# A change to a kernel

A Trainium2 kernel in raw Bass. Each change is traced through the code before it is run; then its result is given, and at the end why.

## The inputs

From the reference program:

~~~python
kernel_name = 'mk_xattn_ffn_d1_seqx_r8_af38a8'
~~~

The reference program's inputs, by name, type and shape:

~~~text
x: float32 [16, 256, 128]
ctx_1024: float32 [16, 1601, 128]
L0_xattn_q_w: float32 [128, 128]
L0_xattn_q_b: float32 [128]
L0_xattn_k_w: float32 [128, 128]
L0_xattn_k_b: float32 [128]
L0_xattn_v_w: float32 [128, 128]
L0_xattn_v_b: float32 [128]
L0_xattn_o_w: float32 [128, 128]
L0_xattn_o_b: float32 [128]
L0_ffn_router_w: float32 [8, 128]
L0_ffn_w1: float32 [8, 128, 512]
L0_ffn_w2: float32 [8, 512, 128]
~~~

## The kernel

This version passes the check below. Parts that the changes do not touch are left out, as marked.

~~~python
from contextlib import ExitStack
import numpy as np
import concourse.bass as bass
from concourse import mybir
F32 = mybir.dt.float32
F32R = mybir.dt.float32r
BF16 = mybir.dt.bfloat16
I32 = mybir.dt.int32
U32 = mybir.dt.uint32
ALU = mybir.AluOpType
ACT = mybir.ActivationFunctionType
AX = mybir.AxisListType.X
P = 128
BATCHES = 16
TOKENS = 256
CONTEXT = 1601
DIM = 128
HEADS = 16
HD = DIM // HEADS
BLOCK = 64
TILES = TOKENS // P
GROUPS = HEADS // 4
UNITS = GROUPS * TILES
EXPERTS = 8
HIDDEN = 512
ALL = BATCHES * TOKENS
CAPACITY = int(1.25 * ALL * 2 / EXPERTS) + 1
QUEUE = 1344
INIT_P = 64
INIT_R = QUEUE // INIT_P
USED = 1284
ROW = DIM + 2
EPS = 1e-5
MASKED = -1e30
FAR = float(1 << 20)
PARTS = 3
PAIRS = 6
FLAG_ROW = PAIRS * HD
MAX_ROWS = FLAG_ROW + 1
CONST_ROWS = P - FLAG_ROW
MASK_ROW = 64
KEY_TILE = [0, 0, 1, 2]
CHUNKS = [512, 512, USED - 1024]
FC = HIDDEN // P
IDENT, COSQ, SINQ, COSK, SINK = 0, P, P + TOKENS, P + 2 * TOKENS, P + 3 * TOKENS
EXPERT = P + 4 * TOKENS
LIMIT = EXPERT + 8
START = LIMIT + 8
TOK = START + 8
CONSTS = TOK + 2
WQ, WQR, WK, WKR, WV, WO, WR = (n * DIM for n in range(7))
WEIGHTS = WR + EXPERTS
def build(nc, x, ctx_in, weights, col_bias, row_bias, consts, consts16, q_rows, k_rows, w1, w2, out):
    scr_q = nc.dram_tensor("q_scratch", [2, MASK_ROW, HEADS * TOKENS], BF16).ap()
    scr_k = nc.dram_tensor("k_scratch", [2, FLAG_ROW, HEADS * TOKENS], BF16).ap()
    scr_m = nc.dram_tensor("maxima_scratch", [2, 2, 2, 16 * P], BF16).ap()
    queues = nc.dram_tensor("queues", [EXPERTS * QUEUE, ROW], F32).ap()
    es = ExitStack()
    with es:
        def sb(name, shape, dt=F32):
            return es.enter_context(nc.sbuf_tensor(name, shape, dt))
        def two(name, shape, dt=F32):
            return [sb(f"{name}{n}", shape, dt) for n in range(2)]
        def sem(name):
            return es.enter_context(nc.semaphore(name))
        bank = [es.enter_context(nc.psum_tensor(f"bank{n}", [P, 512], F32)) for n in range(8)]
        cst = sb("cst", [P, CONSTS])
        cst16 = sb("cst16", [P, 3 * P], BF16)
        wts = sb("wts", [P, WEIGHTS])
        cbias = sb("cbias", [P, 5])
        rbias = sb("rbias", [P, DIM])
        ident = cst[:, IDENT:IDENT + P]
        ident16, earlier16, ones16 = (cst16[:, n * P:(n + 1) * P] for n in range(3))
        count = sb("count", [P, EXPERTS])
        tok = sb("tok", [P, TILES])
        half_neg = sb("half_neg", [P, TILES])
        xin = two("xin", [P, TILES, DIM])
        cin = two("cin", [P, TILES, DIM])
        xn1 = two("xn1", [P, TILES, DIM])
        stats1 = sb("stats1", [P, TILES, 6])
        mv1 = sb("mv1", [P, TILES, 2])
        var1 = sb("var1", [P, TILES])
        rstd1 = sb("rstd1", [P, TILES])
        xcT = two("xcT", [P, 2 * TOKENS])
        straight = sb("straight", [P, 2, TOKENS])
        turned = sb("turned", [P, 2, TOKENS])
        qk = sb("qk", [P, 2, TOKENS])
        rest = sb("rest", [P, 2, TOKENS])
        parts = sb("parts", [P, PARTS, 2, TOKENS], BF16)
        v_sb = two("v_sb", [P, 3, HEADS, 32])
        maxima = two("maxima", [P, HEADS, TILES])
        max_parts = two("max_parts", [P, 2, 8, TILES], BF16)
        maxT = two("maxT", [2 * 8 * TILES, P], BF16)
        probs = two("probs", [P, 512])
        csb = two("csb", [P, GROUPS, TOKENS])
        recip = two("recip", [P, HEADS])
        ctxn = sb("ctxn", [P, TILES, DIM])
        ctxT = sb("ctxT", [P, TOKENS])
        xres = two("xres", [P, TILES, DIM])
        x1 = two("x1", [P, TILES, DIM])
        stats2 = sb("stats2", [P, TILES, 6])
        mv2 = sb("mv2", [P, TILES, 2])
        var2 = sb("var2", [P, TILES])
        rstd2 = sb("rstd2", [P, TILES])
        rows = two("rows", [P, 2, TILES, ROW])
        base = two("base", [P, TILES, DIM])
# ... lines 107 to 111 left out
        top_index = sb("top_index", [P, TILES, 8], U32)
        chosen = sb("chosen", [P, 2, TILES, EXPERTS])
        both16 = sb("both16", [P, TILES, EXPERTS], BF16)
        place = sb("place", [P, TILES, EXPERTS])
        over = sb("over", [P, TILES, EXPERTS])
        place2 = sb("place2", [P, TILES, EXPERTS])
        picked = sb("picked", [P, 2, TILES, EXPERTS])
        index = two("index", [P, 2 * TILES], I32)
        mask_rows = sb("mask_rows", [P, 3, TOKENS], BF16)
        empty = sb("empty", [INIT_P, INIT_R, ROW])
        xs = two("xs", [P, 11, ROW])
        row_gate = two("row_gate", [P, 11])
        row_token = two("row_token", [P, 11], I32)
        w1raw = two("w1raw", [P, HIDDEN])
        w2raw = two("w2raw", [P, FC, DIM])
        w1p = two("w1p", [P, 2, HIDDEN], F32R)
        w2p = two("w2p", [P, 2, FC, DIM], F32R)
        xTp = two("xTp", [P, 2, 512], F32R)
        yT = two("yT", [P, 512])
        ys = two("ys", [P, 4, DIM])
        with ExitStack() as packs:
            def pack_buffers(name, shape):
                return [packs.enter_context(nc.sbuf_tensor(f"{name}{n}", shape, BF16)) for n in range(2)]
            q_pack = pack_buffers("q_pack", [P, HEADS, TOKENS])
            k_pack = pack_buffers("k_pack", [P, 2, HEADS, TOKENS])
        hid = two("hid", [P, FC, 512])
        hidp = two("hidp", [P, 2, FC, 512], F32R)
        S = {}
        for name in """consts_in masks_in pack_rows_in masks_made vbias_mm obias_s x_in c_in init_made init_out dump_out v_ones counted half_set
            stats1_s mv1_s var1_s rstd1_s xn1_s xt_mm xct_s q_mm k_mm roped_q roped_k qk_s part1 rest_s part2 part3
            scr_w packed0 packed1 a_mm max_s mparts mt_mm mt_s mscr_w m_packed0 m_packed1 v_mm v_s b_mm prob_s pv_mm csb_s
            ct_mm rec_s norm_s ctxt_mm ctxt_s y_mm xr_in xrb_s x1_s stats2_s mv2_s var2_s rstd2_s xn2_s
            rowcopy_s base_s tok_s base_out0 base_out1 xn2t_mm xn2t_s logit_mm top_s exp_gate gate_s both_s prefix_mm ranked
            router indexed past_dve past_pool past_sp scattered0 scattered1
            xs_in tags_s w_in w_hi w_lo xt2_mm xt_hi xt_lo up_mm silu_s h_hi h_lo down_mm yt_s yt_mm ys_s added0 added1 added2""".split():
            S[name] = sem(name)
        block = es.enter_context(nc.Block())
        def after(eng, name, per, batch, n=None):
            n = per if n is None else n
            if isinstance(batch, int):
                if batch >= BATCHES:
                    batch, n = BATCHES - 1, per
                if batch * per + n <= 0:
                    return
            eng.wait_ge(S[name], batch * per + n)
        def after_same(eng, name, per, par, pair, ahead):
            n = pair + (par + ahead) // 2
            if not isinstance(n, int) or n >= 0:
                eng.wait_ge(S[f"{name}{(par + ahead) % 2}"], n * per + per)
        CONST_LOADS = 5 * 16
        PACK_ROWS = 6 * 16
        ROUTER = 9
        def apart(eng, name):
            eng.sem_inc(S[name], 1)
        def on(batch):
            return not isinstance(batch, int) or 0 <= batch < BATCHES
        FIRST, LOOP, END, LAST = -4, 2, 10, 18
        def steps(eng, body):
            for k in range(FIRST, LOOP):
                body(k, k % 2, k // 2)
            with eng.Fori(0, (END - LOOP) // 2) as n:
                body(n * 2 + LOOP, 0, n + LOOP // 2)
                body(n * 2 + (LOOP + 1), 1, n + LOOP // 2)
            for k in range(END, LAST):
                body(k, k % 2, k // 2)
        EX_LOOP, EX_END = 1, 7
        def experts(eng, body):
            body(0, 0)
            with eng.Fori(0, (EX_END - EX_LOOP) // 2) as n:
                body(n * 2 + EX_LOOP, 1)
                body(n * 2 + (EX_LOOP + 1), 0)
            body(7, 1)
        NCH = len(CHUNKS)
        def chunk_done(eng, name, per, e, c, n=None):
            n = per if n is None else n
            v = (e * NCH + c) * per + n
            if isinstance(e, int) and v <= 0:
                return
            eng.wait_ge(S[name], v)
        def added_all(eng, e):
            for c in range(NCH):
                eng.wait_ge(S[f"added{c}"], e * (16 * len(tiles_of(c))))
        def tiles_of(c):
            return [(4 * c + t, t * P, min(P, CHUNKS[c] - t * P)) for t in range(-(-CHUNKS[c] // P))]
        @block.sync
        def _(sp):
            def load_x(j, par):
# ... lines 199 to 203 left out
                apart(sp, "past_sp")
                sp.dma_start(xin[par][:], x[j, :, :].rearrange("(t p) c -> p t c", p=P)).then_inc(S["x_in"], 16)
            def load_context(j, par):
                if not on(j):
                    return
                after(sp, "xt_mm", 1, j - 1)
                apart(sp, "past_sp")
                sp.dma_start(cin[par][:], ctx_in[j, 0:TOKENS, :].rearrange("(t p) c -> p t c", p=P)).then_inc(S["c_in"], 16)
            load_x(0, 0)
            load_context(0, 0)
            sp.dma_start(cst[:], consts).then_inc(S["consts_in"], 16)
            sp.dma_start(wts[:], weights).then_inc(S["consts_in"], 16)
            sp.dma_start(cbias[:], col_bias).then_inc(S["consts_in"], 16)
            sp.dma_start(rbias[:], row_bias.unsqueeze(0).to_broadcast([P, DIM])).then_inc(S["consts_in"], 16)
            sp.dma_start(cst16[:], consts16).then_inc(S["consts_in"], 16)
            sp.dma_start(mask_rows[MASK_ROW:P, 0, :], q_rows[MASK_ROW - FLAG_ROW:, :]).then_inc(S["masks_in"], 16)
            sp.dma_start(mask_rows[MASK_ROW:P, 1:3, :], k_rows[MASK_ROW - FLAG_ROW:, :, :]).then_inc(S["masks_in"], 16)
            load_x(1, 1)
            for n in range(2):
                sp.dma_start(scr_q[n, FLAG_ROW:MASK_ROW, :].rearrange("r (h t) -> r h t", h=HEADS),
                             q_rows[0:MASK_ROW - FLAG_ROW, :].unsqueeze(1).to_broadcast(
                                 [MASK_ROW - FLAG_ROW, HEADS, TOKENS])).then_inc(S["pack_rows_in"], 16)
                for v in range(2):
                    sp.dma_start(k_pack[n][FLAG_ROW:MASK_ROW, v, :, :],
                                 k_rows[0:MASK_ROW - FLAG_ROW, v, :].unsqueeze(1).to_broadcast(
                                     [MASK_ROW - FLAG_ROW, HEADS, TOKENS])).then_inc(S["pack_rows_in"], 16)
            def empty_queues(first, last):
                for e in range(first, last):
                    sp.dma_start(queues[e * QUEUE:(e + 1) * QUEUE, :].rearrange("(p r) c -> p r c", p=INIT_P),
                                 empty[:]).then_inc(S["init_out"], 16)
            load_context(1, 1)
            sp.wait_ge(S["init_made"], 2)
            sp.dma_start(out[ALL:ALL + QUEUE, :].rearrange("(p r) c -> p r c", p=INIT_P),
                         empty[:, :, 0:DIM]).then_inc(S["dump_out"], 16)
            empty_queues(0, 2)
            REST_OF_QUEUES = [(2, 4), (4, 6), (6, 7), (7, 8)]
            def parts_out(j, par, s):
                if not on(j):
                    return
                to = (scr_q, scr_k)[s][par, 0:FLAG_ROW, :].rearrange("(n d) (h t) -> (d h) n t", n=PAIRS, h=HEADS)
                if s == 0:
                    for half in range(2):
                        after(sp, f"packed{half}", 32, j - 2)
                        apart(sp, "past_sp")
                    after(sp, "part3", 1, j)
                    apart(sp, "past_sp")
                    for part, at, times in ((0, 0, 3), (1, 3, 2), (2, 5, 1)):
                        sp.dma_start(to[:, at:at + times, :],
                                     parts[:, part, 0, :].unsqueeze(1).to_broadcast([P, times, TOKENS])
                                     ).then_inc(S["scr_w"], 16)
                else:
                    for at, run in ((0, 3), (3, 2), (5, 1)):
                        sp.dma_start(to[:, at:at + run, :], parts[:, 0:run, 1, :]).then_inc(S["scr_w"], 16)
            def pack(j, par, half):
                if not on(j):
# ... lines 259 to 277 left out
            def maxima_in(j, par, half):
# ... lines 279 to 281 left out
                sp.dma_start(q_pack[par][MAX_ROWS:MAX_ROWS + 2, 8 * half:8 * half + 8, :].rearrange("p h t -> p (h t)"),
                             scr_m[par, half]).then_inc(S[f"m_packed{half}"], 16)
            def body(k, par, pair):
                other = 1 - par
                if isinstance(k, int) and k == -2:
                    sp.wait_ge(S["pack_rows_in"], PACK_ROWS)
                pack(k + 1, other, 1)
                maxima_out(k, par, 1)
                parts_out(k + 2, par, 0)
                maxima_in(k, par, 1)
                parts_out(k + 2, par, 1)
                if not (isinstance(k, int) and k == FIRST):
                    if not (isinstance(k, int) and k == FIRST + 1):
                        load_context(k + 4, par)
                    load_x(k + 5, other)
                maxima_out(k + 1, other, 0)
                pack(k + 2, par, 0)
                if on(k - 2):
                    after(sp, "base_s", 1, k - 2)
                    sp.dma_start(out[bass.ds((k - 2) * TOKENS, TOKENS), :].rearrange("(t p) c -> p t c", p=P),
                                 base[par][:]).then_inc(S[f"base_out{par}"], 16)
                maxima_in(k + 1, other, 0)
                if on(k):
                    after(sp, "x1_s", 1, k - 2)
                    apart(sp, "past_sp")
                    after(sp, "xrb_s", 1, k - 1)
                    apart(sp, "past_sp")
                    sp.dma_start(xres[par][:], x[k, :, :].rearrange("(t p) c -> p t c", p=P)).then_inc(S["xr_in"], 16)
                if isinstance(k, int) and -2 <= k < LOOP:
                    empty_queues(*REST_OF_QUEUES[k + 2])
            steps(sp, body)
            def load_expert(e, par):
                if isinstance(e, int) and e >= EXPERTS:
                    return
                if not isinstance(e, int) or e >= 2:
                    sp.wait_ge(S["tags_s"], (e - 1) * 4)
                    apart(sp, "past_sp")
                chunk_done(sp, "xt2_mm", 1, e - 1, 0)
                apart(sp, "past_sp")
                start = e * QUEUE
                sp.dma_start(xs[par][:, 0:10, :],
                             queues[bass.ds(start, 10 * P), :].rearrange("(p t) c -> p t c", t=10)).then_inc(S["xs_in"], 16)
                sp.dma_start(xs[par][0:USED - 10 * P, 10, :],
                             queues[bass.ds(start + 10 * P, USED - 10 * P), :]).then_inc(S["xs_in"], 16)
            def load_weights(e, par):
                if isinstance(e, int) and e >= EXPERTS:
                    return
                if not isinstance(e, int) or e >= 2:
                    sp.wait_ge(S["w_lo"], (e - 1) * 2)
                    apart(sp, "past_sp")
                if not isinstance(e, int) or e >= 1:
                    sp.wait_ge(S["w_hi"], e * 2)
                    apart(sp, "past_sp")
                sp.dma_start(w1raw[par][:], w1[e, :, :]).then_inc(S["w_in"], 16)
                sp.dma_start(w2raw[par][:], w2[e, :, :].rearrange("(c f) h -> f c h", f=P)).then_inc(S["w_in"], 16)
            load_weights(0, 0)
            for n in range(2):
                sp.wait_ge(S[f"scattered{n}"], BATCHES // 2 * 2 * TILES * 16)
            load_expert(0, 0)
            def body2(e, par):
                load_weights(e + 1, 1 - par)
                load_expert(e + 1, 1 - par)
            experts(sp, body2)
            sp.wait_ge(S["init_out"], 16 * EXPERTS)
            sp.wait_ge(S["dump_out"], 16)
            for n in range(2):
                sp.wait_ge(S[f"base_out{n}"], 16 * BATCHES // 2)
            added_all(sp, EXPERTS)
        @block.tensor
        def _(pe):
            def mm(o, l, r, start=True, stop=True):
                return nc.tensor.matmul(o, l, r, start=start, stop=stop)
            ab, bb, cb = bank[0:2], bank[2:4], bank[4]
            m0, m1, m2 = bank[5:8]
            def readers(k, *waits):
                for name, per, batch, n in (waits if isinstance(k, int) else waits[-1:]):
                    after(pe, name, per, batch, n)
            def in_turn(n, this, before):
                return before[n:] + this[:n]
# ... lines 361 to 454 left out
            def context_across(k, par, t):
                j = k - 1
                if on(j):
# ... lines 458 to 462 left out
                    last.then_inc(S["ct_mm"], 1)
            def body(k, par, pair):
                if isinstance(k, int) and k == -1:
                    pe.wait_ge(S["obias_s"], 1)
                for u in range(UNITS):
                    scores_by_key(k, par, u)
                    if u < UNITS - 1:
                        scores_by_query(k + 1, 1 - par, u + 1)
                    else:
                        if isinstance(k, int) and -2 <= k < 0:
                            pe.wait_ge(S["masks_made"], 3 * (k + 3))
                        scores_by_query(k + 2, par, 0)
                    if u == 0:
# ... lines 476 to 499 left out
                    if u == 5:
# ... lines 501 to 506 left out
                        if on(k - 2):
# ... lines 508 to 512 left out
                            mm(m0[:, 16:24], ones16, b[:, 0:8], True, False)
                            mm(m0[:, 16:24], ones16, b[:, 8:16], False, True).then_inc(S["prefix_mm"], 1)
                    if u == 6 and on(k - 1):
                        m2_read(k, 3)
# ... lines 517 to 522 left out
                    else:
                        weigh_values(k, par, u - 1)
            pe.wait_ge(S["consts_in"], CONST_LOADS)
            mm(cb[:, 0:DIM], cbias[:, 4:5].to_broadcast([P, P]), wts[:, WO:WO + DIM]).then_inc(S["vbias_mm"], 1)
            steps(pe, body)
            up, downs, xt, yt = bank[0:4], (bank[4], bank[7]), bank[5], bank[6]
            def rows_across(e, par, c):
                c0 = e * NCH + c
                if c == 0:
                    if isinstance(e, int) and e >= EXPERTS:
                        return
                    pe.wait_ge(S["xs_in"], e * 32 + 32)
                chunk_done(pe, "xt_hi", 1, e, c - 1)
                chunk_done(pe, "xt_lo", 1, e, c - 1)
                for t, col, n in tiles_of(c):
                    last = nc.tensor.transpose(xt[:, col:col + n], xs[par][0:n, t, 0:DIM], ident[0:n, 0:n])
                last.then_inc(S["xt2_mm"], 1)
            def hidden(e, par, c, sp_):
                n = CHUNKS[c]
                chunk_done(pe, "xt_lo", 1, e, c)
                if c == 0:
                    pe.wait_ge(S["w_lo"], 2 * e + 2)
                for f in range(FC):
                    chunk_done(pe, "h_hi", FC, e, c - 1, f + 1)
                    for i, (a, b) in enumerate(((0, 0), (1, 0), (0, 1))):
                        last = mm(up[f][:, 0:n], w1p[par][:, a, f * P:(f + 1) * P], xTp[sp_][:, b, 0:n], i == 0, i == 2)
                    last.then_inc(S["up_mm"], 1)
            def out_of_hidden(e, par, c, sp_):
                n = CHUNKS[c]
                down = downs[sp_]
                chunk_done(pe, "yt_s", 1, e, c - 2)
                for f in range(FC):
                    chunk_done(pe, "h_lo", FC, e, c, f + 1)
                    for i, (a, b) in enumerate(((0, 0), (1, 0), (0, 1))):
                        last = mm(down[:, 0:n], w2p[par][:, a, f, :], hidp[sp_][:, b, f, 0:n],
                                  f == 0 and i == 0, f == FC - 1 and i == 2)
                last.then_inc(S["down_mm"], 1)
            def results_across(e, c, sp_):
                chunk_done(pe, "yt_s", 1, e, c)
                chunk_done(pe, "ys_s", 1, e, c - 1)
                for t, col, n in tiles_of(c):
                    last = nc.tensor.transpose(yt[0:n, (col // P) * DIM:(col // P + 1) * DIM], yT[sp_][:, col:col + n], ident)
                last.then_inc(S["yt_mm"], 1)
            def body2(e, par):
                first = isinstance(e, int) and e == 0
                for c in range(NCH):
                    s = (e_par(par) + c) % 2
                    hidden(e, par, c, s)
                    if c < NCH - 1:
                        rows_across(e, par, c + 1)
                    else:
                        rows_across(e + 1, 1 - par, 0)
                    if c >= 1:
                        out_of_hidden(e, par, c - 1, 1 - s)
                    elif not first:
                        out_of_hidden(e - 1, 1 - par, NCH - 1, 1 - s)
                    if c >= 2:
                        results_across(e, c - 2, s)
                    elif not first:
                        results_across(e - 1, c + 1, s)
            def e_par(par):
                return par * NCH
# ... lines 585 to 613 left out
            def body(k, par, pair):
                copy_maxima(k, 1)
                exponentials(k, par, 0)
                if isinstance(k, int) and k == -1:
                    act.wait_ge(S["v_ones"], 4)
                if on(k + 1):
                    after(act, "v_mm", 1, k + 1)
                    after(act, "pv_mm", UNITS, k - 1)
                    nc.scalar.copy(v_sb[1 - par][:, :, :, 0:HD],
                                   m0[:, 0:3 * P].rearrange("p (a h c) -> p a h c", a=3, c=HD)).then_inc(S["v_s"], 1)
                copy_sums(k - 1, 1 - par, 1)
                exponentials(k, par, 1)
                if on(k + 3):
                    after(act, "xt_mm", 1, k + 3)
                    after(act, "v_mm", 1, k + 1)
                    nc.scalar.copy(xcT[1 - par][:], m1[:]).then_inc(S["xct_s"], 1)
                exponentials(k, par, 2)
                if on(k - 2):
                    after(act, "xn2t_mm", 1, k - 2)
                    after(act, "logit_mm", 1, k - 3)
                    nc.scalar.copy(xn2T[:], m2[:, 0:TOKENS]).then_inc(S["xn2t_s"], 1)
                if on(k - 2):
                    after(act, "xn2_s", 2, k - 2)
                    nc.scalar.copy(rows[par][:, 1, :, 0:DIM], rows[par][:, 0, :, 0:DIM]).then_inc(S["rowcopy_s"], 1)
                exponentials(k, par, 3)
                copy_maxima(k + 1, 0)
                exponentials(k, par, 4)
                copy_sums(k, par, 0)
                if on(k - 2):
                    after(act, "top_s", 1, k - 2)
                    nc.scalar.activation(ediff[:], diff[:], ACT.Exp).then_inc(S["exp_gate"], 1)
                exponentials(k, par, 5)
                if on(k - 1):
                    after(act, "ctxt_mm", 1, k - 1)
                    after(act, "y_mm", 1, k - 2)
                    nc.scalar.copy(ctxT[:], m1[:, 0:TOKENS]).then_inc(S["ctxt_s"], 1)
                exponentials(k, par, 6)
                if on(k + 3):
                    after(act, "qk_s", 1, k + 3)
                    after(act, "scr_w", 96, k + 2)
                    nc.scalar.copy(parts[:, 0, :, :], qk[:]).then_inc(S["part1"], 1)
                exponentials(k, par, 7)
                if on(k + 3):
                    after(act, "rest_s", 1, k + 3)
                    nc.scalar.copy(parts[:, 1, :, :], rest[:]).then_inc(S["part2"], 1)
# ... lines 659 to 679 left out
            def body2(e, par):
                first = isinstance(e, int) and e == 0
                for c in range(NCH):
                    s = (par * NCH + c) % 2
                    for f in range(FC):
                        if f == 2:
                            if c < NCH - 1:
                                split_rows(e, c + 1, 1 - s)
                            else:
                                split_rows(e + 1, 0, 1 - s)
                        chunk_done(act, "up_mm", FC, e, c, f + 1)
                        chunk_done(act, "h_lo", FC, e, c - 2, f + 1)
                        nc.scalar.activation(hid[s][:, f, 0:CHUNKS[c]], up[f][:, 0:CHUNKS[c]], ACT.Silu
                                             ).then_inc(S["silu_s"], 1)
                        if f == 0:
                            chunk_done(act, "down_mm", 1, e, c - 2)
                        nc.scalar.activation(hidp[s][:, 0, f, 0:CHUNKS[c]], up[f][:, 0:CHUNKS[c]], ACT.Silu
                                             ).then_inc(S["h_hi"], 1)
                    if c >= 1:
                        copy_results(e, c - 1, 1 - s)
                    elif not first:
                        copy_results(e - 1, NCH - 1, 1 - s)
                    if c == 0:
                        split_weights(e + 1, 1 - par)
# ... lines 704 to 706 left out
        def _(dve):
# ... lines 708 to 757 left out
            def norm2(k, par, n):
# ... lines 759 to 773 left out
                else:
                    after(dve, "mv2_s", 2, j)
                    after(dve, "rstd2_s", 1, j - 1)
                    v.tensor_scalar(var2[:], mv2[:, :, 1], EPS, None, ALU.add).then_inc(S["var2_s"], 1)
            def normalise_result(k, par, pair, t):
                j = k - 2
                if not on(j):
# ... lines 781 to 785 left out
                v.tensor_scalar(rows[par][:, 0, t, 0:DIM], x1[par][:, t, :], mv2[:, t, 0:1], rstd2[:, t:t + 1],
                                ALU.subtract, ALU.mult).then_inc(S["xn2_s"], 1)
            def context(k):
                j = k - 1
# ... lines 790 to 803 left out
            def rope(k, name, mms, m, which, c0, b0, i):
# ... lines 805 to 809 left out
                v.scalar_tensor_tensor((straight, turned)[i][:, which, :], m[:, i * TOKENS:(i + 1) * TOKENS],
                                       cbias[:, b0 + i:b0 + i + 1], cst[:, c0 + i * TOKENS:c0 + (i + 1) * TOKENS],
                                       ALU.add, ALU.mult).then_inc(S[name], 1)
            def route(k, par, n):
                j = k - 2
                if not on(j):
                    return
                def done(ins):
                    ins.then_inc(S["router"], 1)
                def need(count):
                    after(dve, "router", ROUTER, j, count)
# ... lines 821 to 840 left out
                elif n == 3:
                    need(3)
                    after(dve, "prefix_mm", 1, j - 1)
                    v.tensor_tensor(both16[:], chosen[:, 0, :, :], chosen[:, 1, :, :], ALU.add).then_inc(S["both_s"], 1)
                elif n == 4:
                    after(dve, "prefix_mm", 1, j)
                    dve.wait_ge(S["counted"], 1)
                    after(dve, "ranked", 1, j - 1)
                    done(v.tensor_tensor(place[:], m0[:, 0:16].rearrange("p (t e) -> p t e", t=TILES),
# ... lines 850 to 853 left out
                    done(v.tensor_tensor(over[:], place[:], cst[:, LIMIT:LIMIT + 8].unsqueeze(1).to_broadcast(
                        [P, TILES, EXPERTS]), ALU.is_ge))
                    v.tensor_tensor(count[:], count[:], m0[:, 16:24], ALU.add).then_inc(S["ranked"], 1)
                elif n == 5:
                    need(6)
# ... lines 859 to 861 left out
                elif n == 6:
# ... lines 863 to 866 left out
                    v.tensor_copy(rows[par][:, 0, :, DIM], gate[:, 1, :]).then_inc(S["gate_s"], 1)
                    v.tensor_tensor(rows[par][:, 1, :, DIM], gate[:, 1, :], ediff[:], ALU.mult).then_inc(S["gate_s"], 1)
                else:
                    need(9)
# ... lines 871 to 873 left out
            def masks(n):
                if n == 0:
                    dve.wait_ge(S["masks_in"], 32)
                for dst, src in ((q_pack[n], 0), (k_pack[n][:, 0], 1), (k_pack[n][:, 1], 2)):
                    v.tensor_copy(dst[MASK_ROW:P], mask_rows[MASK_ROW:P, src, :].unsqueeze(1).to_broadcast(
                        [P - MASK_ROW, HEADS, TOKENS])).then_inc(S["masks_made"], 1)
            def start():
                dve.wait_ge(S["vbias_mm"], 1)
                v.tensor_tensor(rbias[:], rbias[:], cb[:, 0:DIM], ALU.add).then_inc(S["obias_s"], 1)
            def body(k, par, pair):
                other = 1 - par
                maximum(k + 1, other, 1)
# ... lines 886 to 931 left out
            def rest_of_rows(e, c, s):
# ... lines 933 to 935 left out
                v.tensor_tensor(xTp[s][:, 1, 0:CHUNKS[c]], xt[:, 0:CHUNKS[c]], xTp[s][:, 0, 0:CHUNKS[c]].bitcast(F32),
                                ALU.subtract).then_inc(S["xt_lo"], 1)
            def rest_of_weights(e, par):
                if isinstance(e, int) and e >= EXPERTS:
                    return
                dve.wait_ge(S["w_hi"], 2 * e + 2)
                v.tensor_tensor(w1p[par][:, 1, :], w1raw[par][:], w1p[par][:, 0, :].bitcast(F32), ALU.subtract
                                ).then_inc(S["w_lo"], 1)
                v.tensor_tensor(w2p[par][:, 1, :, :], w2raw[par][:], w2p[par][:, 0, :, :].bitcast(F32), ALU.subtract
                                ).then_inc(S["w_lo"], 1)
            def weigh_results(e, par, c, s):
                chunk_done(dve, "yt_mm", 1, e, c)
                if isinstance(e, int) or c == 0:
                    dve.wait_ge(S["tags_s"], 4 * e + 4)
                back, since = (c - 2) % NCH, e if c >= 2 else e - 1
                if not isinstance(e, int) or since >= 0:
                    each = 16 * len(tiles_of(back))
                    dve.wait_ge(S[f"added{back}"], since * each + each)
                full = [t for t in tiles_of(c) if t[2] == P]
                part = [t for t in tiles_of(c) if t[2] < P]
                t0, m = full[0][0], len(full)
                ins = v.tensor_tensor(ys[s][:, 0:m, :], yt[:, 0:m * DIM].rearrange("p (t c) -> p t c", c=DIM),
                                      row_gate[par][:, t0:t0 + m].unsqueeze(2).to_broadcast([P, m, DIM]), ALU.mult)
                for t, col, n in part:
                    i = col // P
                    ins = v.tensor_tensor(ys[s][0:n, i, :], yt[0:n, i * DIM:(i + 1) * DIM],
                                          row_gate[par][0:n, t:t + 1].to_broadcast([n, DIM]), ALU.mult)
                ins.then_inc(S["ys_s"], 1)
            rest_of_weights(0, 0)
            rest_of_rows(0, 0, 0)
            def body2(e, par):
                first = isinstance(e, int) and e == 0
                for c in range(NCH):
                    s = (par * NCH + c) % 2
                    for f in range(FC):
                        if f == 2:
                            if c < NCH - 1:
                                rest_of_rows(e, c + 1, 1 - s)
                            else:
                                rest_of_rows(e + 1, 0, 1 - s)
                        chunk_done(dve, "silu_s", FC, e, c, f + 1)
                        chunk_done(dve, "h_hi", FC, e, c, f + 1)
                        v.tensor_tensor(hidp[s][:, 1, f, 0:CHUNKS[c]], hid[s][:, f, 0:CHUNKS[c]],
                                        hidp[s][:, 0, f, 0:CHUNKS[c]].bitcast(F32), ALU.subtract
                                        ).then_inc(S["h_lo"], 1)
                    if c >= 2:
                        weigh_results(e, par, c - 2, s)
                    elif not first:
                        weigh_results(e - 1, 1 - par, c + 1, s)
                    if c == 0:
                        rest_of_weights(e + 1, 1 - par)
            experts(dve, body2)
            e = EXPERTS - 1
            s = (NCH * EXPERTS - 1) % 2
            weigh_results(e, e % 2, NCH - 2, 1 - s)
            weigh_results(e, e % 2, NCH - 1, s)
        @block.gpsimd
        def _(pool):
            g = nc.gpsimd
            g.memset(half_neg[:], -0.5).then_inc(S["half_set"], 1)
            g.memset(empty[:], 0.0).then_inc(S["init_made"], 1)
            pool.wait_ge(S["init_made"], 1)
            g.iota(empty[:, :, DIM + 1].bitcast(I32), pattern=[[1, INIT_R]], base=ALL, channel_multiplier=INIT_R
                   ).then_inc(S["init_made"], 1)
            pool.wait_ge(S["half_set"], 1)
            def rows_out(k, par):
                j = k - 2
                if not on(j):
                    return
                pool.wait_ge(S["init_out"], 16 * EXPERTS)
                after(pool, "gate_s", 3, j)
                after(pool, "rowcopy_s", 1, j)
                after(pool, "tok_s", 2, j)
                apart(pool, "past_pool")
                for n in range(2 * TILES):
                    g.indirect_dma_start(queues, bass.IndirectOffsetOnAxis(ap=index[par][:, n:n + 1], axis=0),
                                         rows[par][:, n // TILES, n % TILES, :], None,
                                         bounds_check=EXPERTS * QUEUE - 1, oob_is_err=False).then_inc(S[f"scattered{par}"], 16)
            def start():
                for n in range(2):
                    g.memset(v_sb[n][:], 0.0).then_inc(S["v_ones"], 1)
                pool.wait_ge(S["v_ones"], 2)
                for n in range(2):
                    g.memset(v_sb[n][:, :, :, HD:2 * HD], 1.0).then_inc(S["v_ones"], 1)
                pool.wait_ge(S["consts_in"], CONST_LOADS)
                g.tensor_copy(count[:], cst[:, START:START + 8]).then_inc(S["counted"], 1)
                g.tensor_copy(tok[:], cst[:, TOK:TOK + 2]).then_inc(S["half_set"], 1)
                pool.wait_ge(S["half_set"], 2)
            def body(k, par, pair):
                if on(k - 2):
                    j = k - 2
                    after(pool, "xn2_s", 2, j)
                    apart(pool, "past_pool")
                    g.tensor_tensor(base[par][:], x1[par][:], rows[par][:, 0, :, 0:DIM], ALU.add).then_inc(S["base_s"], 1)
                    after(pool, "tok_s", 2, j - 1)
                    apart(pool, "past_pool")
                    g.tensor_copy(rows[par][:, :, :, DIM + 1].bitcast(I32),
                                  tok[:].unsqueeze(1).to_broadcast([P, 2, TILES])).then_inc(S["tok_s"], 1)
                    after(pool, "tok_s", 2, j, 1)
                    apart(pool, "past_pool")
                    g.tensor_scalar(tok[:], tok[:], float(TOKENS), None, ALU.add).then_inc(S["tok_s"], 1)
                if on(k + 4):
                    after(pool, "var1_s", 1, k + 4)
                    after(pool, "xn1_s", 2, k + 3)
                    g.tensor_tensor(rstd1[:], var1[:], half_neg[:], ALU.pow).then_inc(S["rstd1_s"], 1)
                if on(k - 1):
                    after(pool, "xr_in", 16, k - 1)
                    pool.wait_ge(S["obias_s"], 1)
                    g.tensor_tensor(xres[1 - par][:], xres[1 - par][:],
                                    rbias[:].unsqueeze(1).to_broadcast([P, TILES, DIM]), ALU.add
                                    ).then_inc(S["xrb_s"], 1)
                if isinstance(k, int) and k == FIRST:
                    start()
                if on(k + 3):
                    after(pool, "roped_q", 2, k + 3)
                    after(pool, "roped_k", 2, k + 3)
                    after(pool, "part1", 1, k + 2)
                    after(pool, "rest_s", 1, k + 2)
                    g.tensor_tensor(qk[:], straight[:], turned[:], ALU.add).then_inc(S["qk_s"], 1)
                    after(pool, "part1", 1, k + 3)
                    after(pool, "part2", 1, k + 2)
                    g.tensor_tensor(rest[:], qk[:], parts[:, 0, :, :], ALU.subtract).then_inc(S["rest_s"], 1)
                if on(k + 3):
                    after(pool, "part2", 1, k + 3)
                    g.tensor_tensor(parts[:, 2, :, :], rest[:], parts[:, 1, :, :], ALU.subtract).then_inc(S["part3"], 1)
                if on(k - 1):
                    after(pool, "var2_s", 1, k - 1)
                    after(pool, "xn2_s", 2, k - 2)
                    g.tensor_tensor(rstd2[:], var2[:], half_neg[:], ALU.pow).then_inc(S["rstd2_s"], 1)
                rows_out(k, par)
            steps(pool, body)
            for n in range(2):
                pool.wait_ge(S[f"base_out{n}"], 16 * BATCHES // 2)
            pool.wait_ge(S["dump_out"], 16)
            def body2(e, par):
                pool.wait_ge(S["xs_in"], e * 32 + 32)
                if not isinstance(e, int) or e > 0:
                    added_all(pool, e - 1)
                apart(pool, "past_pool")
                for n, a, b in ((P, 0, 10), (USED - 10 * P, 10, 11)):
                    g.tensor_copy(row_gate[par][0:n, a:b], xs[par][0:n, a:b, DIM]).then_inc(S["tags_s"], 1)
                    g.tensor_copy(row_token[par][0:n, a:b], xs[par][0:n, a:b, DIM + 1].bitcast(I32)
                                  ).then_inc(S["tags_s"], 1)
                for c in range(NCH):
                    s = (par * NCH + c) % 2
                    chunk_done(pool, "ys_s", 1, e, c)
                    if c == 0:
                        pool.wait_ge(S["tags_s"], 4 * e + 4)
                    if c == 0 and (not isinstance(e, int) or e > 0):
                        added_all(pool, e)
                    apart(pool, "past_pool")
                    for t, col, n in tiles_of(c):
                        g.indirect_dma_start(out, bass.IndirectOffsetOnAxis(
                            ap=row_token[par][0:n, t:t + 1], axis=0),
                            ys[s][0:n, col // P, :], None, compute_op=ALU.add).then_inc(S[f"added{c}"], 16)
            experts(pool, body2)
            added_all(pool, EXPERTS)
def shape_constants():
    f = np.float32
    c = np.zeros((P, CONSTS), f)
    c[:, IDENT:IDENT + P] = np.eye(P, dtype=f)
    half = HD // 2
    freqs = (f(1.0) / f(10000.0) ** (np.arange(half, dtype=f) / f(half))).astype(f)
    ang = np.arange(TOKENS, dtype=f)[None, :] * freqs[(np.arange(P) // HEADS) % half][:, None]
    cos, sin = np.cos(ang).astype(f), np.sin(ang).astype(f)
    sin = np.where((np.arange(P) // HEADS < half)[:, None], -sin, sin)
    scale = f(HD ** -0.5)
    c[:, COSQ:COSQ + TOKENS], c[:, SINQ:SINQ + TOKENS] = cos * scale, sin * scale
    c[:, COSK:COSK + TOKENS], c[:, SINK:SINK + TOKENS] = cos, sin
    e = np.arange(EXPERTS)
    c[:, EXPERT:EXPERT + 8] = e
    c[:, LIMIT:LIMIT + 8] = e * QUEUE + CAPACITY
    c[:, START:START + 8] = e * QUEUE
    c[:, TOK:TOK + 2] = np.arange(P)[:, None] + np.arange(TILES) * P
    c16 = np.zeros((P, 3 * P), f)
    c16[:, 0:P] = np.eye(P)
    c16[:, P:2 * P] = np.triu(np.ones((P, P)), 1)
    c16[:, 2 * P:] = 1
    t = np.arange(TOKENS)
    q = np.zeros((CONST_ROWS, TOKENS), f)
    q[0] = t < BLOCK
    q[MASK_ROW - FLAG_ROW:] = (t % BLOCK)[None, :] == np.arange(BLOCK)[:, None]
    k = np.zeros((CONST_ROWS, 2, TOKENS), f)
    k[0] = np.where(t // BLOCK == 1, MASKED, 0)
    k[1:3] = 1
    j, r = np.arange(BLOCK)[:, None], (t % BLOCK)[None, :]
    for odd in range(2):
        under = (t // BLOCK % 2 == odd)[None, :]
        k[MASK_ROW - FLAG_ROW:, odd] = np.where(np.where(under, r <= j, r >= j), 0, MASKED)
    b = mybir.dt.np(BF16)
    return c, c16.astype(b), q.astype(b), k.astype(b)
def kernel(x, ctx_1024, L0_xattn_q_w, L0_xattn_q_b, L0_xattn_k_w, L0_xattn_k_b, L0_xattn_v_w, L0_xattn_v_b,
# ... lines 1128 to 1149 left out
    ins = [nc.dram_tensor(n, a.shape, mybir.dt.from_np(a.dtype), kind="ExternalInput").ap() for n, a in arrays.items()]
    out = nc.dram_tensor("out", [ALL + QUEUE, DIM], F32, kind="ExternalOutput").ap()
# ... lines 1152 to 1155 left out
~~~

## The check

Each version is built for the chip and then run in the instruction-level simulator with its race detector on. The run must end, and the outputs must be finite and agree with the reference within bounds. A version can fail by a data race, a semaphore race, a deadlock, NaN or inf, wrong values, a read of memory that it has not written, or a refusal by the build. The simulator fills memory that was never written with NaN and refuses most reads of bytes that still belong to an earlier tile.

## Change 1, to the kernel above

~~~diff
--- before.py
+++ after.py
@@ -48,6 +48,10 @@
 START = LIMIT + 8
 TOK = START + 8
 CONSTS = TOK + 2
+PAIR_ROWS = 2 * ALL + QUEUE
+RUN = ALL // P
+SHARES = 8
+SHARE = RUN // SHARES
 WQ, WQR, WK, WKR, WV, WO, WR = (n * DIM for n in range(7))
 WEIGHTS = WR + EXPERTS
 def build(nc, x, ctx_in, weights, col_bias, row_bias, consts, consts16, q_rows, k_rows, w1, w2, out):
@@ -55,6 +59,7 @@
     scr_k = nc.dram_tensor("k_scratch", [2, FLAG_ROW, HEADS * TOKENS], BF16).ap()
     scr_m = nc.dram_tensor("maxima_scratch", [2, 2, 2, 16 * P], BF16).ap()
     queues = nc.dram_tensor("queues", [EXPERTS * QUEUE, ROW], F32).ap()
+    pairs = nc.dram_tensor("pairs", [PAIR_ROWS, DIM], F32).ap()
     es = ExitStack()
     with es:
         def sb(name, shape, dt=F32):
@@ -72,27 +77,15 @@
         ident = cst[:, IDENT:IDENT + P]
         ident16, earlier16, ones16 = (cst16[:, n * P:(n + 1) * P] for n in range(3))
         count = sb("count", [P, EXPERTS])
-        tok = sb("tok", [P, TILES])
+        tok = sb("tok", [P, 2, TILES])
         half_neg = sb("half_neg", [P, TILES])
-        xin = two("xin", [P, TILES, DIM])
-        cin = two("cin", [P, TILES, DIM])
-        xn1 = two("xn1", [P, TILES, DIM])
         stats1 = sb("stats1", [P, TILES, 6])
         mv1 = sb("mv1", [P, TILES, 2])
         var1 = sb("var1", [P, TILES])
         rstd1 = sb("rstd1", [P, TILES])
-        xcT = two("xcT", [P, 2 * TOKENS])
-        straight = sb("straight", [P, 2, TOKENS])
-        turned = sb("turned", [P, 2, TOKENS])
-        qk = sb("qk", [P, 2, TOKENS])
-        rest = sb("rest", [P, 2, TOKENS])
-        parts = sb("parts", [P, PARTS, 2, TOKENS], BF16)
-        v_sb = two("v_sb", [P, 3, HEADS, 32])
         maxima = two("maxima", [P, HEADS, TILES])
         max_parts = two("max_parts", [P, 2, 8, TILES], BF16)
         maxT = two("maxT", [2 * 8 * TILES, P], BF16)
-        probs = two("probs", [P, 512])
-        csb = two("csb", [P, GROUPS, TOKENS])
         recip = two("recip", [P, HEADS])
         ctxn = sb("ctxn", [P, TILES, DIM])
         ctxT = sb("ctxT", [P, TOKENS])
@@ -118,7 +111,6 @@
         picked = sb("picked", [P, 2, TILES, EXPERTS])
         index = two("index", [P, 2 * TILES], I32)
         mask_rows = sb("mask_rows", [P, 3, TOKENS], BF16)
-        empty = sb("empty", [INIT_P, INIT_R, ROW])
         xs = two("xs", [P, 11, ROW])
         row_gate = two("row_gate", [P, 11])
         row_token = two("row_token", [P, 11], I32)
@@ -129,21 +121,40 @@
         xTp = two("xTp", [P, 2, 512], F32R)
         yT = two("yT", [P, 512])
         ys = two("ys", [P, 4, DIM])
-        with ExitStack() as packs:
-            def pack_buffers(name, shape):
-                return [packs.enter_context(nc.sbuf_tensor(f"{name}{n}", shape, BF16)) for n in range(2)]
-            q_pack = pack_buffers("q_pack", [P, HEADS, TOKENS])
-            k_pack = pack_buffers("k_pack", [P, 2, HEADS, TOKENS])
+        with ExitStack() as attention:
+            def early(name, shape, dt=F32):
+                return attention.enter_context(nc.sbuf_tensor(name, shape, dt))
+            def early_two(name, shape, dt=F32):
+                return [early(f"{name}{n}", shape, dt) for n in range(2)]
+            q_pack = early_two("q_pack", [P, HEADS, TOKENS], BF16)
+            k_pack = early_two("k_pack", [P, 2, HEADS, TOKENS], BF16)
+            v_sb = early_two("v_sb", [P, 3, HEADS, 32])
+            csb = early_two("csb", [P, GROUPS, TOKENS])
+            probs = early_two("probs", [P, 512])
+            xcT = early_two("xcT", [P, 2 * TOKENS])
+            straight = early("straight", [P, 2, TOKENS])
+            turned = early("turned", [P, 2, TOKENS])
+            qk = early("qk", [P, 2, TOKENS])
+            rest = early("rest", [P, 2, TOKENS])
+            parts = early("parts", [P, PARTS, 2, TOKENS], BF16)
+            xin = early_two("xin", [P, TILES, DIM])
+            cin = early_two("cin", [P, TILES, DIM])
+            xn1 = early_two("xn1", [P, TILES, DIM])
+            empty = early("empty", [INIT_P, INIT_R, ROW])
+            zeros = early("zeros", [P, 4 * DIM])
         hid = two("hid", [P, FC, 512])
         hidp = two("hidp", [P, 2, FC, 512], F32R)
+        total = sb("total", [P, RUN, DIM])
+        pair = [sb(f"pair{n}", [P, SHARE, 2, DIM]) for n in range(SHARES)]
         S = {}
-        for name in """consts_in masks_in pack_rows_in masks_made vbias_mm obias_s x_in c_in init_made init_out dump_out v_ones counted half_set
+        for name in """consts_in masks_in pack_rows_in masks_made vbias_mm obias_s x_in c_in init_made init_out zeros_made pairs_clear v_ones counted half_set
             stats1_s mv1_s var1_s rstd1_s xn1_s xt_mm xct_s q_mm k_mm roped_q roped_k qk_s part1 rest_s part2 part3
             scr_w packed0 packed1 a_mm max_s mparts mt_mm mt_s mscr_w m_packed0 m_packed1 v_mm v_s b_mm prob_s pv_mm csb_s
             ct_mm rec_s norm_s ctxt_mm ctxt_s y_mm xr_in xrb_s x1_s stats2_s mv2_s var2_s rstd2_s xn2_s
             rowcopy_s base_s tok_s base_out0 base_out1 xn2t_mm xn2t_s logit_mm top_s exp_gate gate_s both_s prefix_mm ranked
             router indexed past_dve past_pool past_sp scattered0 scattered1
-            xs_in tags_s w_in w_hi w_lo xt2_mm xt_hi xt_lo up_mm silu_s h_hi h_lo down_mm yt_s yt_mm ys_s added0 added1 added2""".split():
+            xs_in tags_s w_in w_hi w_lo xt2_mm xt_hi xt_lo up_mm silu_s h_hi h_lo down_mm yt_s yt_mm ys_s added0 added1 added2
+            total_in pair_in0 pair_in1 pair_in2 pair_in3 pair_in4 pair_in5 pair_in6 pair_in7 first_s total_s out_done""".split():
             S[name] = sem(name)
         block = es.enter_context(nc.Block())
         def after(eng, name, per, batch, n=None):
@@ -233,10 +244,12 @@
                                  empty[:]).then_inc(S["init_out"], 16)
             load_context(1, 1)
             sp.wait_ge(S["init_made"], 2)
-            sp.dma_start(out[ALL:ALL + QUEUE, :].rearrange("(p r) c -> p r c", p=INIT_P),
-                         empty[:, :, 0:DIM]).then_inc(S["dump_out"], 16)
             empty_queues(0, 2)
             REST_OF_QUEUES = [(2, 4), (4, 6), (6, 7), (7, 8)]
+            def clear_pairs(n):
+                sp.dma_start(pairs[0:2 * ALL, :].rearrange("(p n r) c -> p n (r c)", p=P, n=4)[:, n, :]
+                             .rearrange("p (r c) -> p r c", c=4 * DIM),
+                             zeros[:].unsqueeze(1).to_broadcast([P, 4, 4 * DIM])).then_inc(S["pairs_clear"], 16)
             def parts_out(j, par, s):
                 if not on(j):
                     return
@@ -309,6 +322,10 @@
                     sp.dma_start(xres[par][:], x[k, :, :].rearrange("(t p) c -> p t c", p=P)).then_inc(S["xr_in"], 16)
                 if isinstance(k, int) and -2 <= k < LOOP:
                     empty_queues(*REST_OF_QUEUES[k + 2])
+                if isinstance(k, int) and LAST - 4 <= k:
+                    if k == LAST - 4:
+                        sp.wait_ge(S["zeros_made"], 1)
+                    clear_pairs(k - (LAST - 4))
             steps(sp, body)
             def load_expert(e, par):
                 if isinstance(e, int) and e >= EXPERTS:
@@ -341,12 +358,23 @@
             def body2(e, par):
                 load_weights(e + 1, 1 - par)
                 load_expert(e + 1, 1 - par)
+                if isinstance(e, int) and e == 0:
+                    for n in range(2):
+                        sp.wait_ge(S[f"base_out{n}"], 16 * BATCHES // 2)
+                    sp.dma_start(total[:], out[0:ALL, :].rearrange("(p r) c -> p r c", p=P)).then_inc(S["total_in"], 16)
             experts(sp, body2)
             sp.wait_ge(S["init_out"], 16 * EXPERTS)
-            sp.wait_ge(S["dump_out"], 16)
-            for n in range(2):
-                sp.wait_ge(S[f"base_out{n}"], 16 * BATCHES // 2)
+            sp.wait_ge(S["pairs_clear"], 16 * 4)
             added_all(sp, EXPERTS)
+            both = pairs[0:2 * ALL, :].rearrange("(p r w) c -> p r w c", p=P, w=2)
+            for n in range(SHARES):
+                sp.dma_start(pair[n][:], both[:, n * SHARE:(n + 1) * SHARE, :, :]).then_inc(S[f"pair_in{n}"], 16)
+            sp.wait_ge(S["total_in"], 16)
+            for n in range(SHARES):
+                sp.wait_ge(S["total_s"], n + 1)
+                sp.dma_start(out[0:ALL, :].rearrange("(p r) c -> p r c", p=P)[:, n * SHARE:(n + 1) * SHARE, :],
+                             total[:, n * SHARE:(n + 1) * SHARE, :]).then_inc(S["out_done"], 16)
+            sp.wait_ge(S["out_done"], 16 * SHARES)
         @block.tensor
         def _(pe):
             def mm(o, l, r, start=True, stop=True):
@@ -989,14 +1017,22 @@
             s = (NCH * EXPERTS - 1) % 2
             weigh_results(e, e % 2, NCH - 2, 1 - s)
             weigh_results(e, e % 2, NCH - 1, s)
+            dve.wait_ge(S["total_in"], 16)
+            for n in range(SHARES):
+                here = total[:, n * SHARE:(n + 1) * SHARE, :]
+                dve.wait_ge(S[f"pair_in{n}"], 16)
+                v.tensor_tensor(here, here, pair[n][:, :, 0, :], ALU.add).then_inc(S["first_s"], 1)
+                dve.wait_ge(S["first_s"], n + 1)
+                v.tensor_tensor(here, here, pair[n][:, :, 1, :], ALU.add).then_inc(S["total_s"], 1)
         @block.gpsimd
         def _(pool):
             g = nc.gpsimd
             g.memset(half_neg[:], -0.5).then_inc(S["half_set"], 1)
             g.memset(empty[:], 0.0).then_inc(S["init_made"], 1)
             pool.wait_ge(S["init_made"], 1)
-            g.iota(empty[:, :, DIM + 1].bitcast(I32), pattern=[[1, INIT_R]], base=ALL, channel_multiplier=INIT_R
+            g.iota(empty[:, :, DIM + 1].bitcast(I32), pattern=[[1, INIT_R]], base=2 * ALL, channel_multiplier=INIT_R
                    ).then_inc(S["init_made"], 1)
+            g.memset(zeros[:], 0.0).then_inc(S["zeros_made"], 1)
             pool.wait_ge(S["half_set"], 1)
             def rows_out(k, par):
                 j = k - 2
@@ -1019,8 +1055,10 @@
                     g.memset(v_sb[n][:, :, :, HD:2 * HD], 1.0).then_inc(S["v_ones"], 1)
                 pool.wait_ge(S["consts_in"], CONST_LOADS)
                 g.tensor_copy(count[:], cst[:, START:START + 8]).then_inc(S["counted"], 1)
-                g.tensor_copy(tok[:], cst[:, TOK:TOK + 2]).then_inc(S["half_set"], 1)
-                pool.wait_ge(S["half_set"], 2)
+                for choice in range(2):
+                    g.tensor_scalar(tok[:, choice, :], cst[:, TOK:TOK + 2], 2.0, float(choice), ALU.mult, ALU.add
+                                    ).then_inc(S["half_set"], 1)
+                pool.wait_ge(S["half_set"], 3)
             def body(k, par, pair):
                 if on(k - 2):
                     j = k - 2
@@ -1030,10 +1068,10 @@
                     after(pool, "tok_s", 2, j - 1)
                     apart(pool, "past_pool")
                     g.tensor_copy(rows[par][:, :, :, DIM + 1].bitcast(I32),
-                                  tok[:].unsqueeze(1).to_broadcast([P, 2, TILES])).then_inc(S["tok_s"], 1)
+                                  tok[:]).then_inc(S["tok_s"], 1)
                     after(pool, "tok_s", 2, j, 1)
                     apart(pool, "past_pool")
-                    g.tensor_scalar(tok[:], tok[:], float(TOKENS), None, ALU.add).then_inc(S["tok_s"], 1)
+                    g.tensor_scalar(tok[:], tok[:], float(2 * TOKENS), None, ALU.add).then_inc(S["tok_s"], 1)
                 if on(k + 4):
                     after(pool, "var1_s", 1, k + 4)
                     after(pool, "xn1_s", 2, k + 3)
@@ -1064,9 +1102,7 @@
                     g.tensor_tensor(rstd2[:], var2[:], half_neg[:], ALU.pow).then_inc(S["rstd2_s"], 1)
                 rows_out(k, par)
             steps(pool, body)
-            for n in range(2):
-                pool.wait_ge(S[f"base_out{n}"], 16 * BATCHES // 2)
-            pool.wait_ge(S["dump_out"], 16)
+            pool.wait_ge(S["pairs_clear"], 16 * 4)
             def body2(e, par):
                 pool.wait_ge(S["xs_in"], e * 32 + 32)
                 if not isinstance(e, int) or e > 0:
@@ -1081,13 +1117,11 @@
                     chunk_done(pool, "ys_s", 1, e, c)
                     if c == 0:
                         pool.wait_ge(S["tags_s"], 4 * e + 4)
-                    if c == 0 and (not isinstance(e, int) or e > 0):
-                        added_all(pool, e)
                     apart(pool, "past_pool")
                     for t, col, n in tiles_of(c):
-                        g.indirect_dma_start(out, bass.IndirectOffsetOnAxis(
-                            ap=row_token[par][0:n, t:t + 1], axis=0),
-                            ys[s][0:n, col // P, :], None, compute_op=ALU.add).then_inc(S[f"added{c}"], 16)
+                        g.indirect_dma_start(pairs, bass.IndirectOffsetOnAxis(
+                            ap=row_token[par][0:n, t:t + 1], axis=0), ys[s][0:n, col // P, :], None,
+                            bounds_check=PAIR_ROWS - 1, oob_is_err=False).then_inc(S[f"added{c}"], 16)
             experts(pool, body2)
             added_all(pool, EXPERTS)
 def shape_constants():
~~~

### Trace

1. Hunks in order.
- Constants: PAIR_ROWS = 2*4096+1344 = 9536, RUN = 32, SHARES = 8, SHARE = 4.
- DRAM: new `pairs` [9536, 128].
- SBUF: `tok` becomes [P,2,2]. The packs' scope is renamed `attention` and takes in v_sb, csb, probs, xcT, straight, turned, qk, rest, parts, xin, cin, xn1, empty and a new `zeros`. `total` and `pair0..7` come after hid/hidp.
- Semaphores: dump_out goes; zeros_made, pairs_clear, total_in, pair_in0..7, first_s, total_s and out_done come.
- SP: no dump fill, `clear_pairs` at k = 14..17, load of `total` in body2(0), and a new tail.
- DVE: two adds per share at the end.
- Pool: iota base 8192, memset of `zeros`, new `tok` setup and step, waits on base_out and dump_out replaced by pairs_clear, `added_all(pool, e)` removed, scatter into `pairs` as a plain write with a bounds check.

2. Overlays, in bytes per partition from the scope's start. q_pack 2*8192 and k_pack 2*16384 make 49152; hid 2*8192 and hidp 2*16384 make 49152. So hid/hidp cover exactly the packs, as before. From 49152 on: v_sb 12288, csb 8192, probs 4096, xcT 4096, straight+turned 4096, qk+rest 4096, parts 3072, xin, cin and xn1 2048 each, empty 10920, zeros 2048, in all 59048. `total` is 16384 and covers v_sb and csb0. pair0 covers csb1, pair1 probs, pair2 xcT, pair3 straight/turned, pair4 qk/rest, pair5 parts and xin0, pair6 xin1, cin and xn1_0, pair7 xn1_1 and 3072 bytes of empty. The pairs end at 49152, short of zeros, which starts at about 57000.

3. Space. The peak grows only by zeros (2048) and tok (8), since total and the pairs fit under the old buffers. The printed buffers outside the scope come to about 77 KB. With 108200 the sum is near 186 KB, well below the about 208 KiB that are usable. The few unseen small buffers cannot close that gap.

4. Can the `total` load overwrite v_sb or csb0 while attention still reads them? SP issues it after waiting scattered0 and scattered1 at 8*4*16 = 512 each, and base_out0/1 at 128 each. The scatters of batch 15 were issued after `gate_s`, `rowcopy_s` and `tok_s`; rowcopy_s follows xn2_s, which follows x1 of batch 15. By the printed names, that needs y_mm, ctxt_s, ct_mm and csb_s in turn, hence the last reads of csb and of v_sb (pv_mm). Parts of context and values are left out, but a result for batch 15 cannot exist without them. That chain holds.

5. The pair loads come later still, after `init_out` 128, `pairs_clear` 64 and `added_all(sp, 8)`. The DMAs that read `empty` have therefore completed. `parts` was read by the scr_w DMAs, whose data the packs of batch 15 had to contain; the wait inside pack is left out. qk, rest, straight and turned end with the Pool adds that precede part3. No live reader remains on the printed lines.

6. Zero fill. For `clear_pairs(n)`, 8192 rows give p=128, n=4, r=16; the slice is [128, 2048], refolded to [128,4,512], and the source is zeros [128,512] broadcast to [128,4,512]. The shapes agree. k = 14,15,16,17 gives n = 0..3, all Python integers because END = 10. zeros_made is awaited at k = 14. Pool waits 64 before its first scatter, so fill and scatter are ordered.

7. Tokens. `tok` = 2*(p + 128t) + choice; half_set reaches 1+2 = 3, and 3 is awaited. Each batch adds 512, so token T, choice w maps to row 2T+w, at most 8191, exact in fp32. The copy's shapes are [P,2,2] on both sides. The step waits `tok_s` for the copy, and the next copy waits for the step. The two setup instructions write disjoint columns. mult and add with two immediates is an ordinary tensor_scalar in SBUF.

8. Padding rows. iota gives 8192 + 21p + r, at most 8192+1343 = 9535 = PAIR_ROWS-1, so the bound drops none. Rows within one DMA are distinct. The Trainium skill warns about repeated destination indices in one scatter; none arise, because each token/choice pair occupies one queue position.

9. Does removing `added_all(pool, e)` let two experts write the same padding row unordered? All experts share rows 8192+q. DVE's weigh_results waits added{back} before ys_s:
- (e,0) waits for added1 of e-1.
- (e,1) waits for added2 of e-1.
- (e,2) waits for added0 of e.

Take e=1, c=0. Pool passes ys_s = 4, so added1 ≥ 64; added0 ≥ 64 was already required by (0,2). Only (0,2) may still be in flight. Its tiles 8, 9, 10 hold q%10 in {8,9} with q<1280, or q = 1280..1283. (1,0) holds q%10 in 0..3 below 1280. The rows are disjoint.

(1,1) follows added1 and added2 of expert 0; (1,2) follows added2. A middle trip e=4 and the last e=7 have the same form. Real tokens have unique rows and nothing accumulates, so there is no read-modify-write. This suspicion closes on `dve.wait_ge(S[f"added{back}"], since * each + each)`.

10. Semaphore counts without that wait. Can increments of a later expert fill an earlier wait? (e,1) is issued only after ys_s of (e,1), after DVE at (e,0) saw added1 at e*64. The other two have the same form: no added{c} has two experts in flight. The top-of-body `added_all(pool, e-1)` still protects row_token and is already met. The final waits ask for full totals.

11. Final combine. `total` holds out rows 32p+r. `both` is row 64p+2r+w, that is token 32p+r, choice w; shapes are [128,4,2,128] and, per share, [128,4,128]. DVE waits total_in 16 and pair_in{n} 16, adds, waits first_s n+1, and adds again. SP waits total_s n+1 and stores. The load of `total` was waited before the stores into out, and it follows both base_out streams. Both DVE inputs start at partition 0, so the quadrant hazard does not arise. Dropped choices read the zero fill.

12. Deadlock? SP's base_out waits depend on DMAs it issued itself. Pool and DVE do not wait on SP's tail until pair_in, by which time their expert work is done. total_s needs only pair_in and total_in. No cycle. The printed dump_out waits on SP and Pool were both removed.

13. `out` keeps rows 4096..5439, which nothing now writes. Before, they held dump rows rather than results, so a comparison with the reference has to drop them. The lines that do this in `kernel` are left out, and the verdict does not rest on them.

14. Weighing: no fault found. The riskiest new access is the plain scatter of (e,0) beside (e-1,2), closed by DVE's added{back} wait and the disjoint tile positions. Next is the `total` load over v_sb/csb0, closed by SP's scattered waits. Some doubt stays with the unwritten tail of `out`. The forecast is a pass.

Verdict before the run: it passes the check (chance of passing: 85 in 100).

### Result

The version passed the check. It also gave the right result on a Trainium2 chip.

## Why change 1 passed

A near version failed with a semaphore race:

~~~text
SemaphoreRace: DVE (I-7648) waits for semaphore $203 pair_in >= 16, which can be met by SP (I-822) (incremented it to 16) and also by SP (I-829) (incremented it to 128): on hardware the wait may pass after either.
~~~

From that version to this one:

~~~diff
--- before.py
+++ after.py
@@ -155,5 +155,5 @@
             router indexed past_dve past_pool past_sp scattered0 scattered1
             xs_in tags_s w_in w_hi w_lo xt2_mm xt_hi xt_lo up_mm silu_s h_hi h_lo down_mm yt_s yt_mm ys_s added0 added1 added2
-            total_in pair_in first_s total_s out_done""".split():
+            total_in pair_in0 pair_in1 pair_in2 pair_in3 pair_in4 pair_in5 pair_in6 pair_in7 first_s total_s out_done""".split():
             S[name] = sem(name)
         block = es.enter_context(nc.Block())
@@ -369,5 +369,5 @@
             both = pairs[0:2 * ALL, :].rearrange("(p r w) c -> p r w c", p=P, w=2)
             for n in range(SHARES):
-                sp.dma_start(pair[n][:], both[:, n * SHARE:(n + 1) * SHARE, :, :]).then_inc(S["pair_in"], 16)
+                sp.dma_start(pair[n][:], both[:, n * SHARE:(n + 1) * SHARE, :, :]).then_inc(S[f"pair_in{n}"], 16)
             sp.wait_ge(S["total_in"], 16)
             for n in range(SHARES):
@@ -1021,5 +1021,5 @@
             for n in range(SHARES):
                 here = total[:, n * SHARE:(n + 1) * SHARE, :]
-                dve.wait_ge(S["pair_in"], 16 * n + 16)
+                dve.wait_ge(S[f"pair_in{n}"], 16)
                 v.tensor_tensor(here, here, pair[n][:, :, 0, :], ALU.add).then_inc(S["first_s"], 1)
                 dve.wait_ge(S["first_s"], n + 1)
~~~

The easiest place to break is the final combine. SP issues eight loads back to back with `sp.dma_start(pair[n][:], ...)`, and none waits for another. DVE then starts on `pair[0]` while the other loads may still be moving. The line that keeps this right is `dve.wait_ge(S[f"pair_in{n}"], 16)`: each semaphore has one DMA, so 16 can only mean that all of that share has landed.

The near version counted all eight on `pair_in` and waited for `16 * n + 16`. The message names its first wait, `pair_in >= 16`, as one that SP (I-822) or SP (I-829) can meet. Eight increments of 16 make 128, the figure given for I-829. The deciding rule is in the Trainium skill's DMA page: a DMA's 16 arrives as separate engine completions, and with two DMAs in flight on one semaphore, later ones can fill the count before the earlier data has landed. The message states the consequence: on hardware the wait may pass after either increment.

In the near version DVE could therefore have added stale bytes of `pair[0]`. That harm on a chip was not run.

The other risk is the plain scatter without `added_all(pool, e)`. `dve.wait_ge(S[f"added{back}"], since * each + each)` leaves only the previous expert's chunk 2 in flight beside a new chunk 0. Their padding rows differ, because tile t below 10 holds queue positions 10p+t and tile 10 holds 1280 to 1283.

The trace in hindsight. The forecast was right. Step 11 cites `pair_in{n}` 16 for each share, the line that decides against the near version. It does not ask why eight separate semaphores are needed, though step 10 puts that question to `added{c}`. Step 9's counts recompute: `ys_s` 4, `added1` 64, and disjoint tile positions.

Step 5 is false in "qk, rest, straight and turned end with the Pool adds that precede part3". The last read of `rest` is the subtract that itself increments `part3`; the conclusion stands.

Steps 4 and 5 rest partly on left-out lines of context, values and pack. The result settles, for the checker, the overlays and the space. It also settles step 13's doubt: the unwritten tail of `out` did not fail the check.

To carry over. When a change issues several DMA loads back to back and a consumer takes them one at a time, check that each load in flight has its own semaphore, or that the consumer first waits for the total of all the loads in flight: a running total of 16 per load does not show which load has landed.
